# A change to a kernel

A Trainium2 kernel in raw Bass. Each change is traced through the code before it is run; then its result is given, and at the end why.

## The inputs

The reference program's inputs, by name, type and shape:

~~~text
x: float32 [8, 112, 256]
ctx_1024: float32 [8, 375, 256]
condB_tau: float32 [8]
fside_BxS2_0: float32 [8, 375]
condB_pt: float32 [8]
_lenS2: int32 [8]
L0_xcond_Wq: float32 [256, 256]
L0_xcond_bq: float32 [256]
L0_xcond_Wk: float32 [256, 256]
L0_xcond_bk: float32 [256]
L0_xcond_Wv: float32 [256, 256]
L0_xcond_bv: float32 [256]
L0_xcond_Wo: float32 [256, 256]
L0_xcond_bo: float32 [256]
L0_ffn_w1: float32 [1024, 256]
L0_ffn_conv_w: float32 [1024, 1, 3]
L0_ffn_conv_b: float32 [1024]
L0_ffn_w2: float32 [256, 1024]
L1_xcond_W_a: float32 [256, 256]
L1_xcond_W_c: float32 [256, 512]
L1_ffn_W1: float32 [8, 256, 1024]
L1_ffn_b1: float32 [8, 1024]
L1_ffn_W2: float32 [8, 1024, 256]
L1_ffn_b2: float32 [8, 256]
L1_ffn_Wr: float32 [256, 8]
L1_ffn_br: float32 [8]
~~~

## The kernel

This version passes the check below. Parts that the changes do not touch are left out, as marked.

~~~python
import concourse.bass as bass
from concourse import mybir
from contextlib import ExitStack, nullcontext
def pixart_block(nc, A, out):
    fp32 = mybir.dt.float32
    bf16 = mybir.dt.bfloat16
    i32 = mybir.dt.int32
    ALU = mybir.AluOpType
    ACT = mybir.ActivationFunctionType
    X = mybir.AxisListType.X
    B, T, D = A["x"].shape
    L = A["ctx_1024"].shape[1]
    NH, DK = 16, 16
    KT = 3
    LT = L // KT
    DC = D // 128
    HM = NH // DC
    HG = 4
    NG = NH // HG
    F0 = A["L0_ffn_w1"].shape[0]
# ... lines 21 to 27 stand in the diff
    TERMS = [(0, 0), (0, 1), (0, 2), (1, 0), (1, 1), (2, 0)]
    KS = 16 * len(TERMS)
    KD = KS + 3
    KX = KD + 3
    MAGIC = 12582912.0
    EPS = 1e-5
    QMAX = 127.0
    ctx = ExitStack()
    with ctx:
        def sb(name, shape, dt=fp32):
            return ctx.enter_context(nc.sbuf_tensor(name, shape, dt))
        def sem(name):
            return ctx.enter_context(nc.semaphore(name))
        def dram(name, shape, dt=fp32):
            return nc.dram_tensor(name, shape, dt).ap()
        d_k = [dram(f"d_k{i}", [DC, 3, 128, L], bf16) for i in range(2)]
        d_q = [dram(f"d_q{i}", [DC, 3, 128, T], bf16) for i in range(2)]
        d_nm = [dram(f"d_nm{i}", [3 * NH, T], bf16) for i in range(2)]
        d_delta = dram("d_delta", [B, 3, L], bf16)
        d_mask = dram("d_mask", [B, 3 * L])
        d_x3 = dram("d_x3", [B, T, D])
        d_xn3 = dram("d_xn3", [B, T, D])
        d_eb = dram("d_eb", [3, NE, FB], bf16)
        XW = 2 * D + 2
        d_xs = dram("d_xs", [NB * 128, XW])
        EW = DC * F1 + M1 * D
        W = sb("W", [128, NE, EW])
        late = W[:, :, :].rearrange("p e n -> p (e n)")
        LATE0 = 3 * EW
        taken = [LATE0]
        def carve(words):
            a = taken[0]
            taken[0] += words
            assert taken[0] <= (NE - 1) * EW
            return late[:, a:a + words]
        kst = [carve(NH * L // 2).bitcast(bf16).rearrange("p (h l) -> p h l", h=NH) for _ in range(2)]
        qst = [carve(NH * T // 2).bitcast(bf16).rearrange("p (h t) -> p h t", h=NH) for _ in range(2)]
        pexp = [carve(KT * HG * T).rearrange("p (k n) -> p k n", k=KT) for _ in range(2)]
        vaug = [carve(KT * NH * 32).rearrange("p (k h c) -> p k h c", k=KT, h=NH) for _ in range(2)]
        kf = carve(DC * L).rearrange("p (m l) -> p m l", m=DC)
        kr = carve(DC * L).rearrange("p (m l) -> p m l", m=DC)
        kt3 = carve(3 * DC * L // 2).bitcast(bf16).rearrange("p (m t l) -> p m t l", t=3, m=DC)
        st3 = W[:, NE - 1, :]
        nat_qkv = st3[:, 0:3 * 512].rearrange("p (w m d) -> p w m d", w=3, m=DC)
        nat_o = st3[:, 1536:2048].rearrange("p (m d) -> p m d", m=DC)
        nat_c = st3[:, 2048:3072].rearrange("p (m d) -> p m d", m=DC)
        nat_f = [W[:, 2, i * 2048:(i + 1) * 2048] for i in range(2)]
# ... lines 75 to 84 stand in the diff
        w1T = sb("w1T", [128, DC, F0], bf16)
        w2T = sb("w2T", [128, M0, D], bf16)
        bq = sb("bq", [128, DC])
        bk4 = sb("bk4", [128, DC])
        bv = sb("bv", [128, DC])
        bo_b = sb("bo_b", [T, D])
        br_b = sb("br_b", [T, NE])
        cw = sb("cw", [128, M0, 3])
        cb = sb("cb", [128, M0])
        idf = sb("idf", [128, 128])
        idb = sb("idb", [128, 128], bf16)
# ... lines 96 to 101 stand in the diff
        prep8 = spare[:, 0:12 * L].bitcast(fp32).rearrange("p (k l) -> p k l", k=6)
        prepb = spare[:, 12 * L:15 * L].rearrange("p (k l) -> p k l", k=3)
        prepi = sb("prepi", [B, 1], i32)
        prepc = sb("prepc", [B, 5])
        HOLD = 12752
        hold = sb("hold", [128, HOLD])
        used = [0]
        def hb(rows, *dims, dt=fp32):
            n = 1
            for d in dims:
                n *= d
            words = n if dt == fp32 else (n + 1) // 2
            a = used[0]
            used[0] += words
            assert used[0] <= HOLD, used[0]
            v = hold[0:rows, a:a + words]
            if dt != fp32:
                v = v.bitcast(dt)
            if len(dims) == 2:
                v = v.rearrange("p (a b) -> p a b", a=dims[0])
            if len(dims) == 3:
                v = v.rearrange("p (a b c) -> p a b c", a=dims[0], b=dims[1])
            return v
        cx = hb(LT, KT, D)
        xn0 = hb(T, D)
# ... lines 127 to 146 left out
        zero = hb(128, D + 1)
        x3 = zero[0:T, 0:D]
        xm = hb(T, D)
        ebn = hold[0:NE, used[0]:used[0] + FB]
        msk = hb(T, 3, L)
        al = hb(T, L)
        alT = hb(LT, KT, T)
        xn2T = hb(128, DC, T)
        tT = hb(128, DC, T)
        cT = hb(128, DC, T)
        thx = hb(T, D)
        scr = hb(T, L)
        big = W[:, NE - 1, :]
        hs = big[:, 0:M0 * (T + 2)].rearrange("p (m t) -> p m t", m=M0)
        yc = big[:, 1024:1024 + M0 * T].rearrange("p (m t) -> p m t", m=M0)
        th = big[:, 2048:2048 + M0 * T].rearrange("p (m t) -> p m t", m=M0)
        hq = big[:, 3072:3072 + M0 * T // 2].bitcast(bf16).rearrange("p (m t) -> p m t", m=M0)
        stB = big[:, 1920:1920 + T]
        dg = big[0:T, 2944:2944 + T]
        used[0] = 0
        xall = hb(T, B, XW)
        w8 = hb(T, B, NE)
        thr, cmp1 = (hb(128, NE, NB - NE + 1) for _ in range(2))
        jix = hb(128, NB, NE - 1)
        earlier = hb(128, NE, NE)
# ... lines 172 to 179 stand in the diff
        oh, m_d3, m_e3, base = (hb(T, B, NE) for _ in range(4))
        ohb = hb(T, B, NE, dt=bf16)
        cmp2 = hb(128, NB, NE - 1)
        cmp3 = hb(128, NE, NE)
        nblk, bs = (hb(128, NE) for _ in range(2))
        ebj = hb(128, NB + 1)
        ebi = hb(1, NB + 1).bitcast(i32)
        sel = hb(3 * NE, NB)
        rid = hb(128, 4)
        tid = hb(128, 4).bitcast(i32)
        selx = w1T[0:3 * NE, :, :].rearrange("p k f -> p (k f)")[:, 0:NB * 128].rearrange("p (j c) -> p j c", j=NB)
        ebt = w2T[0:3 * NE, :, :].rearrange("p m d -> p (m d)")[:, 0:FB]
        lgall = sb("lgall", [T, B, NE])
        tau = sb("tau", [128, B])
        mx = sb("mx", [T, NH])
        rs = sb("rs", [T, NH])
        nr = sb("nr", [T, NH])
        nm = sb("nm", [T, 3, NH], bf16)
        nmT = sb("nmT", [3 * NH, T], bf16)
        bst = sb("bst", [T, 4, 6])
        mv = sb("mv", [T, 4, 2])
        ve = sb("ve", [T, 4])
        rstd = sb("rstd", [T, 4])
        tiny = sb("tiny", [T, 16])
        brow = kf[0:1].rearrange("o m l -> o (m l)")[:, 0:2 * D].rearrange("o (w d) -> o w d", w=2)
        bperm = kr[0:1].rearrange("o m l -> o (m l)")[:, 0:2 * D].rearrange("o (w d) -> o w d", w=2)
        mi = sb("mi", [T, B], i32)
        m_g = sb("m_g", [T, 8, B])
        tri = sb("tri", [T, T], bf16)[:, :]
        ps = ctx.enter_context(nc.psum_tensor("ps", [128, 8, 512], fp32))
        pS = [ps[:, i, :] for i in range(3)]
        pU = ps[:, 3, :]
        pO = ps[:, 4, :]
        pAB = ps[:, 5:7, :]
        pC = ps[:, 7, :]
        pCb = pC.bitcast(bf16)
        pOb = pO.bitcast(bf16)
        alT_ps = sem("alT_ps")
        alT_sb = sem("alT_sb")
        al_ready = sem("al_ready")
# ... lines 220 to 225 stand in the diff
        bo_made = sem("bo_made")
        wscl_made = sem("wscl_made")
        win_loaded = sem("win_loaded")
        tr_w = sem("tr_w")
        qkvT_sb = sem("qkvT_sb")
        qkv_loaded = sem("qkv_loaded")
        mask_written = sem("mask_written")
        mask_made = sem("mask_made")
        f_loaded = sem("f_loaded")
        eb_step = sem("eb_step")
        delta_written = sem("delta_written")
        delta_made = sem("delta_made")
        co_loaded = sem("co_loaded")
        bk4_made = sem("bk4_made")
        bperm_made = sem("bperm_made")
        c_ps = sem("c_ps")
        c_sb = sem("c_sb")
        cnt_ps = sem("cnt_ps")
        const_loaded = sem("const_loaded")
        cxT_ps = sem("cxT_ps")
        cxT_sb = sem("cxT_sb")
        cx_loaded = sem("cx_loaded")
        cxt_loaded = sem("cxt_loaded")
        dg2_ps = sem("dg2_ps")
        dg2_ready = sem("dg2_ready")
        dve_step = sem("dve_step")
        e_ready = sem("e_ready")
        eb_loaded = sem("eb_loaded")
        eb_made = sem("eb_made")
        eb_written = sem("eb_written")
        ebt_loaded = sem("ebt_loaded")
        exp_done = sem("exp_done")
        f_ps = sem("f_ps")
        g_made = sem("g_made")
# ... lines 260 to 267 stand in the diff
        idents = sem("idents")
        iota_made = sem("iota_made")
        k_evac = sem("k_evac")
        k_ps = sem("k_ps")
        k_written = sem("k_written")
        kh_made = sem("kh_made")
        km_made = sem("km_made")
        kr_made = sem("kr_made")
        kst_loaded = sem("kst_loaded")
        kt3_ready = sem("kt3_ready")
        lg_ready = sem("lg_ready")
        m_d = sem("m_d")
        m_e = sem("m_e")
        m_iota = sem("m_iota")
        m_oh = sem("m_oh")
        m_slots = sem("m_slots")
        msk_loaded = sem("msk_loaded")
        mx_done = sem("mx_done")
        mx_loaded = sem("mx_loaded")
        nmT_ps = sem("nmT_ps")
        nmT_sb = sem("nmT_sb")
        nm_loaded = sem("nm_loaded")
        nm_ready = sem("nm_ready")
        nm_written = sem("nm_written")
        o_evac = sem("o_evac")
# ... lines 293 to 323 left out
        w_loaded = sem("w_loaded")
# ... lines 325 to 344 left out
        xn3_stored = sem("xn3_stored")
# ... lines 346 to 348 left out
        y_ps = sem("y_ps")
# ... lines 350 to 359 left out
        def blocks(eng):
            return eng.value_load(ebi[0:1, NB:NB + 1], min_val=SURE, max_val=NB)
# ... lines 362 to 369 left out
        def _(sp):
            def rows(b):
                if b >= 1:
                    sp.wait_ge(cxT_ps, b)
                sp.dma_start(cx[:, :, :], A["ctx_1024"][b].rearrange("(k p) d -> p k d", p=LT)).then_inc(cx_loaded, 16)
# ... lines 375 to 378 left out
                sp.dma_start(x0[b % 2][:, :], A["x"][b]).then_inc(x_loaded, 16)
# ... lines 380 to 397 left out
            def p_stackq(b):
# ... lines 399 to 402 left out
                for r, (tq, _) in enumerate(TERMS):
# ... lines 404 to 412 left out
            def u_cx(b):
                if b >= 1:
                    sp.wait_ge(c_ps, b)
                sp.dma_start(cx_t[:, :, :], A["ctx_1024"][b].rearrange("(k p) d -> p k d", p=LT)).then_inc(cxt_loaded, 16)
# ... lines 417 to 424 left out
            def store(b):
# ... lines 426 to 428 left out
                sp.dma_start(d_xn3[b], xm[:, :]).then_inc(xn3_stored, 16)
# ... lines 430 to 448 left out
            sp.dma_start(prep8[:, 0, :], A["fside_BxS2_0"]).then_inc(prep_loaded, 16)
            for i, n in ((1, "Wk"), (0, "Wq"), (2, "Wv")):
                sp.dma_start(nat_qkv[:, i], A[f"L0_xcond_{n}"].rearrange("(m p) d -> p m d", p=128)).then_inc(qkv_loaded, 16)
            rows(0)
            sp.dma_start(prepc[:, 0:1], A["condB_pt"].unsqueeze(1)).then_inc(win_loaded, 16)
            sp.dma_start(prepi[:, :], A["_lenS2"].unsqueeze(1)).then_inc(win_loaded, 16)
            sp.dma_start(nat_f[0].rearrange("p (m d) -> p m d", m=M0), A["L0_ffn_w1"].rearrange("(m p) d -> p m d", p=128)).then_inc(f_loaded, 16)
            sp.dma_start(nat_f[1].rearrange("p (m d) -> p m d", m=DC), A["L0_ffn_w2"].rearrange("(m p) d -> p m d", p=128)).then_inc(f_loaded, 16)
            sp.dma_start(nat_o, A["L0_xcond_Wo"].rearrange("(m p) d -> p m d", p=128)).then_inc(co_loaded, 16)
            sp.dma_start(nat_c, A["L1_xcond_W_c"].rearrange("(m p) d -> p m d", p=128)).then_inc(co_loaded, 16)
# ... lines 459 to 474 left out
            sp.dma_start(ebt, d_eb.rearrange("t e f -> (t e) f")).then_inc(ebt_loaded, 16)
            sp.wait_ge(x3_stored, 16 * (B - 1))
            sp.wait_ge(xn3_stored, 16 * (B - 1))
# ... lines 478 to 482 left out
            sp.wait_ge(xn3_stored, 16 * B)
# ... lines 484 to 493 left out
        def _(pe):
            def mm(o, l, r, start, stop):
                return pe.matmul(o, lhsT=l, rhs=r, start=start, stop=stop, skip_group_check=True)
            def tr(o, i, ident):
                n = i.shape[0]
                return pe.transpose(o, i, ident[0:n, 0:n])
            pe.wait_ge(idents, 1)
            pe.wait_ge(qkv_loaded, 16 * 3)
            for w in (1, 0, 2):
                for m in range(DC):
                    for k in range(DC):
                        a = (k * DC + m) * 128
                        last = tr(ps[:, w, a:a + 128], nat_qkv[:, w, m, k * 128:k * 128 + 128], idf)
                last.then_inc(tr_qkv, 1)
            pe.wait_ge(bperm_made, 1)
            for w in range(2):
                for m in range(DC):
                    last = mm(pO[:, 2 * w + m:2 * w + m + 1], bperm[0:1, w, 128 * m:128 * m + 128], onesf[0:1, 0:1],
# ... lines 512 to 514 left out
            def w_sum(b):
                if b == 0:
                    pe.wait_ge(wsum_made, 2)
                    mm(pU[:, 0:2], onesf[:, :], wsum[:, :], True, True).then_inc(prep_ps, 1)
            @batch
            def w_bo(b):
                if b == 0:
                    pe.wait_ge(const_loaded, 16 * 8)
                    pe.wait_ge(w_evac, 7)
                    for k in range(DC):
                        last = mm(pU[0:T, 0:D], bv[:, k:k + 1].to_broadcast([128, T]), WoT[:, k, :], k == 0, k == DC - 1)
                    last.then_inc(prep_ps, 1)
            @batch
            def w_tr(b, n):
                if b == 0:
# ... lines 530 to 541 left out
                    for m in range(DC):
                        if n < 2:
                            for k in range(2):
                                last = tr(bank[:, k * D + m * 128:k * D + m * 128 + 128],
                                          nat_c[:, m, (2 * n + k) * 128:(2 * n + k) * 128 + 128], idf)
                        elif n == 2:
                            for k in range(DC):
                                last = tr(bank[:, k * D + m * 128:k * D + m * 128 + 128], nat_o[:, m, k * 128:k * 128 + 128], idf)
                        elif n < 5:
                            for t in range(m * M0 // 2, (m + 1) * M0 // 2):
                                a = t * D + (n - 3) * 128
                                last = tr(bankb[:, t * 128:t * 128 + 128], qw_b[0][:, a:a + 128], idb)
                        else:
                            for t in range(4):
                                a = m * F0 + (4 * (n - 5) + t) * 128
                                last = tr(bankb[:, t * D + m * 128:t * D + m * 128 + 128], qw_b[1][:, a:a + 128], idb)
                    last.then_inc(tr_w, 1)
            @batch
            def p_cxT(b):
# ... lines 561 to 568 left out
                for k in range(DC):
                    for t in range(KT):
                        last = tr(pAB[:, k, LT * t:LT * t + LT], cx[:, t, 128 * k:128 * k + 128], idf)
                last.then_inc(cxT_ps, 1)
                pe.wait_ge(xn0_ready, b + 1)
                for k in range(DC):
                    last = tr(pAB[:, k, 384:384 + T], xn0[:, 128 * k:128 * k + 128], idf)
                last.then_inc(xn0T_ps, 1)
            @batch
            def p_k(b):
                pe.wait_ge(cxT_sb, b + 1)
                pe.wait_ge(xn0T_sb, b + 1)
                for m in range(DC):
                    for k in range(DC):
                        last = mm(pAB[:, m, 0:L], WkT[:, k, m, :], cxT[b % 3][:, k, :], k == 0, k == DC - 1)
                last.then_inc(k_ps, 1)
            @batch
            def p_vq(b):
                pe.wait_ge(k_evac, b + 1)
                for t in range(KT):
                    for k in range(DC):
                        last = mm(pAB[0:LT, t // 2, (t % 2) * D:(t % 2) * D + D], cxT[b % 3][:, k, LT * t:LT * t + LT],
                                  WvT[:, k, :], k == 0, k == DC - 1)
                last.then_inc(v_ps, 1)
                for m in range(DC):
                    for k in range(DC):
                        last = mm(pAB[:, 1, D + T * m:D + T * m + T], WqT[:, k, m, :], xn0T[:, k, :], k == 0, k == DC - 1)
                last.then_inc(q_ps, 1)
            @batch
            def a_scores(b, h):
# ... lines 599 to 605 left out
                mm(pS[h % 3][0:T, 0:L], qst[b % 2][0:KD, h, :], kst[b % 2][0:KD, h, :], True, True).then_inc(s_ps, 1)
            @batch
            def a_max(b):
# ... lines 609 to 611 left out
                tr(pOb[0:3 * NH, 0:T], nm[:, :, :].rearrange("p t h -> p (t h)"), idb).then_inc(nmT_ps, 1)
            @batch
            def a_scoresT(b, g):
                if g == 0:
                    pe.wait_ge(nm_loaded, 16 * (b + 1))
                for t in range(KT):
# ... lines 618 to 620 left out
                    for j in range(HG):
                        last = mm(pS[n % 3][0:LT, T * j:T * j + T], kst[b % 2][0:KX, HG * g + j, LT * t:LT * t + LT],
# ... lines 623 to 625 left out
            def a_pv(b, g):
# ... lines 627 to 630 left out
                for t in range(KT):
                    for j in range(HG):
                        last = mm(pO[32 * j:32 * j + 32, T * g:T * g + T], vaug[b % 2][0:LT, t, HG * g + j, :],
# ... lines 634 to 636 left out
            def t_oT(b):
# ... lines 638 to 642 left out
                for g in range(NG):
                    last = tr(pC[0:T, 128 * g:128 * g + 128], osb[:, T * g:T * g + T], idf)
                last.then_inc(oT_ps, 1)
            @batch
            def t_onT(b):
                pe.wait_ge(on_ready, b + 1)
                for k in range(DC):
                    last = tr(pC[:, T * k:T * k + T], on[:, 128 * k:128 * k + 128], idf)
                last.then_inc(onT_ps, 1)
            @batch
            def t_oproj(b):
                pe.wait_ge(onT_sb, b + 1)
                for k in range(DC):
                    last = mm(pC[0:T, 0:D], onT[:, k, :], WoT[:, k, :], k == 0, k == DC - 1)
                last.then_inc(oproj_ps, 1)
            @batch
            def t_xqT(b):
                pe.wait_ge(xq_ready, b + 1)
                for k in range(DC):
                    tr(pCb[:, T * k:T * k + T], xq[:, 128 * k:128 * k + 128], idb)
                mm(pC[:, 128:128 + T], onesf[0:T, :], dg[:, :], True, True).then_inc(xqT_ps, 1)
            @batch
            def t_h(b, half):
# ... lines 666 to 668 left out
                for m in range(M0 // 2):
                    for k in range(DC):
                        f = (half * M0 // 2 + m) * 128
                        last = mm(pC[:, T * m:T * m + T], w1T[:, k, f:f + 128], xqT[:, k, :], k == 0, k == DC - 1)
                last.then_inc(h_ps, 1)
            @batch
            def t_amcT(b):
                pe.wait_ge(amc_ready, b + 1)
                tr(pC[0:T, 0:128], amc[:, :], idf).then_inc(amcT_ps, 1)
            @batch
            def t_dg2(b):
                pe.wait_ge(dg2_ready, b + 1)
                mm(pC[:, 128:128 + T], onesf[0:T, :], dg[:, :], True, True).then_inc(dg2_ps, 1)
            @batch
            def t_down(b):
                pe.wait_ge(hq_ready, b + 1)
                for m in range(M0):
                    last = mm(pC[0:T, 0:D], hq[:, m, :], w2T[:, m, :], m == 0, m == M0 - 1)
                last.then_inc(f_ps, 1)
            @batch
            def u_xn2T(b):
# ... lines 690 to 694 left out
                for k in range(DC):
                    last = tr(pU[:, T * k:T * k + T], xm[:, 128 * k:128 * k + 128], idf)
                last.then_inc(xn2T_ps, 1)
            @batch
            def u_t(b):
# ... lines 700 to 702 left out
                for m in range(DC):
                    for k in range(DC):
                        last = mm(pU[:, T * m:T * m + T], Wa[:, k, 128 * m:128 * m + 128], xn2T[:, k, :], k == 0, k == DC - 1)
                last.then_inc(t_ps, 1)
            @batch
            def u_sc(b):
                pe.wait_ge(t_sb, b + 1)
                for k in range(DC):
                    last = mm(pU[0:T, 0:L], tT[:, k, :], cxT[b % 3][:, k, :], k == 0, k == DC - 1)
                last.then_inc(sc_ps, 1)
            @batch
            def u_alT(b):
                pe.wait_ge(al_ready, b + 1)
                for t in range(KT):
                    last = tr(pU[0:LT, T * t:T * t + T], al[:, LT * t:LT * t + LT], idf)
                last.then_inc(alT_ps, 1)
            @batch
            def u_c(b):
                pe.wait_ge(alT_sb, b + 1)
                pe.wait_ge(cxt_loaded, 16 * (b + 1))
                for m in range(DC):
                    for t in range(KT):
                        last = mm(pU[:, T * m:T * m + T], cx_t[:, t, 128 * m:128 * m + 128], alT[:, t, :], t == 0, t == KT - 1)
                last.then_inc(c_ps, 1)
            @batch
            def u_wc(b):
                pe.wait_ge(c_sb, b + 1)
                for k in range(2 * DC):
                    last = mm(pU[0:T, 0:D], cT[:, k, :] if k < DC else xn2T[:, k - DC, :], WcT[:, k, :],
# ... lines 732 to 734 left out
            def u_router(b):
                pe.wait_ge(xn3_ready, b + 1)
                pe.wait_ge(thx_ready, b + 1)
                for k in range(DC):
                    last = tr(pU[:, T * k:T * k + T], xm[:, 128 * k:128 * k + 128], idf)
                last.then_inc(xn3T_ps, 1)
                pe.wait_ge(xn3T_sb, b + 1)
                for k in range(DC):
                    last = mm(pU[0:T, 256:256 + NE], cT[:, k, :], Wr[:, k, :], k == 0, k == DC - 1)
# ... lines 744 to 786 left out
                a_scoresT(i - 1, 1)
                a_pv(i - 1, 0)
                a_scoresT(i - 1, 2)
                t_dg2(i - 2)
                a_pv(i - 1, 1)
                w_tr(i, 2)
                u_router(i - 3)
                w_tr(i, 3)
                w_tr(i, 4)
            pe.wait_ge(filled, 1)
            pe.wait_ge(m_oh, 1)
            pe.wait_ge(x2_ready, B)
            mm(pC[0:T, 0:B * NE], tri[0:T, 0:T], ohb.rearrange("t b e -> t (b e)"), True, False)
            for b in range(B - 1):
                n = B - 1 - b
                mm(pC[0:T, (b + 1) * NE:B * NE], onesb[0:T, 0:T], ohb[:, b:b + 1, :].to_broadcast([T, n, NE]), False, n == 1)
            for b in range(B):
                last = mm(pC[:, B * NE:B * NE + NE], onesb[0:T, :], ohb[:, b, :], b == 0, b == B - 1)
            last.then_inc(cnt_ps, 1)
            pe.wait_ge(m_slots, 1)
            def e_xT(j):
                pe.wait_ge(xs_loaded[j % 4], 16 * (j // 4 + 1))
                if j >= 1:
                    pe.wait_ge(xT_sb, j)
                for k in range(DC):
# ... lines 812 to 844 stand in the diff
                return pe.value_load(ebi[0:1, j:j + 1], min_val=0, max_val=NE - 1)
            e_xT(0)
            pe.wait_ge(sel_ready, 1)
            pe.wait_ge(ebt_loaded, 16)
            pe.wait_ge(w_loaded, 16 * 2 * NE)
            total = blocks(pe)
            e_up(0)
            e_xT(1)
            for j in range(NB):
                if j + 1 < NB:
                    with filled_block(pe, total, j + 1):
                        e_up(j + 1)
# ... lines 857 to 863 stand in the diff
            def copy(dst, src):
                return act.activation(dst, src, ACT.Copy)
            def load_expert(e):
                act.dma_start(W[:, e, 0:DC * F1].rearrange("p (k f) -> p k f", k=DC),
# ... lines 868 to 875 stand in the diff
                act.wait_ge(tr_qkv, n + 1)
                for k in range(DC):
                    last = copy(dst[:, k, :, :].rearrange("p m (d h) -> p m d h", h=HM),
                                ps[:, w, k * D:k * D + D].rearrange("p (m h d) -> p m d h", m=DC, h=HM))
                last.then_inc(qkvT_sb, 1)
            act.wait_ge(tr_qkv, 3)
            copy(WvT[:, :, :].rearrange("p k d -> p (k d)"), ps[:, 2, :]).then_inc(qkvT_sb, 1)
            act.dma_start(tau[:, :], A["condB_tau"].partition_broadcast(128)).then_inc(const_loaded, 16)
            act.dma_start(bv[:, :], A["L0_xcond_bv"].rearrange("(k p) -> p k", p=128),
                          allow_slow_non_contiguous=True).then_inc(const_loaded, 16)
            act.dma_start(bo_b[:, :], A["L0_xcond_bo"].partition_broadcast(T)).then_inc(const_loaded, 16)
            act.dma_start(br_b[:, :], A["L1_ffn_br"].partition_broadcast(T)).then_inc(const_loaded, 16)
            act.dma_start(cw[:, :, :], A["L0_ffn_conv_w"].rearrange("(m p) o j -> p m (o j)", p=128)).then_inc(const_loaded, 16)
            act.dma_start(cb[:, :], A["L0_ffn_conv_b"].rearrange("(m p) -> p m", p=128),
# ... lines 890 to 895 stand in the diff
                    act.wait_ge(mask_made, 1)
                    act.activation(prep8[:, 5, :], prep8[:, 2, :], ACT.Exp, scale=-1.0 / 128.0).then_inc(gauss_made, 1)
            @batch
            def w_sb(b, n):
                if b == 0:
                    act.wait_ge(tr_w, n + 1)
                    bank = (pC, pU)[n % 2]
                    if n < 2:
                        dst = WcT[:, 2 * n:2 * n + 2, :].rearrange("p k d -> p (k d)")
                    elif n == 2:
                        dst = WoT[:, :, :].rearrange("p k d -> p (k d)")
                    elif n < 5:
                        dst = w1T[:, n - 3, :]
                    else:
                        dst = w2T[:, 4 * (n - 5):4 * (n - 5) + 4, :].rearrange("p m d -> p (m d)")
                    copy(dst, bank if n < 3 else bank.bitcast(bf16)).then_inc(w_evac, 1)
            @batch
            def w_early(b):
                if b < 3:
                    if b == 0:
                        act.wait_ge(w_evac, 7)
                        act.wait_ge(eb_written, 16)
                    load_expert(b)
            @batch
            def w_late(b):
# ... lines 921 to 931 left out
            def p_cxT(b):
# ... lines 933 to 936 left out
                copy(cxT[b % 3][:, :, :], pAB[:, :, 0:L]).then_inc(cxT_sb, 1)
                if b >= 1:
                    act.wait_ge(q_ps, b)
                copy(xn0T[:, :, :], pAB[:, :, 384:384 + T]).then_inc(xn0T_sb, 1)
            @batch
            def p_kf(b):
# ... lines 943 to 947 left out
                for m in range(DC):
                    last = act.activation(kf[:, m, :], pAB[:, m, 0:L], ACT.Identity, bias=bk4[:, m:m + 1], scale=0.25)
# ... lines 950 to 959 left out
            def p_v(b):
# ... lines 961 to 966 left out
                for t in range(KT):
                    last = copy(vaug[b % 2][0:LT, t, :, 0:DK],
                                pAB[0:LT, t // 2, (t % 2) * D:(t % 2) * D + D].rearrange("p (h c) -> p h c", c=DK))
# ... lines 970 to 989 left out
            def t_osb(b):
# ... lines 991 to 993 left out
                copy(osb[:, :], pO[:, 0:HG * T]).then_inc(o_evac, 1)
# ... lines 995 to 1010 left out
            def t_center(b, half):
# ... lines 1012 to 1016 left out
                for m in range(half * M0 // 2, (half + 1) * M0 // 2):
                    last = act.activation(yc[:, m, :], hs[:, m, 1:1 + T], ACT.Identity, bias=cb[:, m:m + 1], scale=cw[:, m, 1:2])
                last.then_inc(yc_done, 1)
            @batch
            def t_tanh(b, half):
# ... lines 1022 to 1024 left out
                ms = slice(half * M0 // 2, (half + 1) * M0 // 2)
# ... lines 1026 to 1039 left out
            def u_e(b):
# ... lines 1041 to 1043 left out
                act.activation(al[:, :], scr, ACT.Exp, bias=tiny[:, 8:9], accum_out=tiny[:, 9:10]).then_inc(e_ready, 1)
# ... lines 1045 to 1075 left out
                w_early(i - 2)
                w_late(i - 2)
                p_cxT(i)
                u_e(i - 3)
                p_kf(i)
                p_km(i)
                t_xqT(i - 2)
                u_alT(i - 3)
                w_gauss(i)
                t_center(i - 2, 0)
                t_center(i - 2, 1)
                u_c(i - 3)
                t_tanh(i - 2, 0)
                t_tanh(i - 2, 1)
                u_thx(i - 3)
                a_exp(i - 1, 0)
                a_exp(i - 1, 1)
                p_v(i)
                p_qh(i)
                w_sb(i, 0)
                u_router(i - 3)
                p_qm(i)
                a_exp(i - 1, 2)
                a_exp(i - 1, 3)
                w_sb(i, 1)
                u_xn2T(i - 2)
# ... lines 1102 to 1116 stand in the diff
            pool.memset(idb[:, :], 0.0)
            pool.memset(onesf[:, :], 1.0)
            pool.memset(onesb[:, :], 1.0)
            pool.memset(tri, 1.0)
            pool.memset(expo[:, :], -0.5).then_inc(ones_made, 1)
            pool.iota(prep8[:, 1, :], [[1, L]], base=0, channel_multiplier=0, allow_small_or_imprecise_dtypes=True)\
                .then_inc(iota_made, 1)
            pool.wait_ge(ones_made, 1)
            for m in (idf, idb):
                last = pool.affine_select(out=m[:, :], in_=m[:, :], compare_op=ALU.not_equal, fill=1.0, base=0,
                                          pattern=[[-1, 128]], channel_multiplier=1)
            last.then_inc(idents, 1)
            pool.affine_select(out=tri, in_=tri, compare_op=ALU.is_gt, fill=0.0, base=0,
                               pattern=[[1, T]], channel_multiplier=-1).then_inc(filled, 1)
            @batch
            def w_fill(b, n):
                if b == 0:
                    pool.wait_ge(filled, n)
                    if n == 1:
                        pool.wait_ge(ln_rstd[0], 1)
                        for i in range(2):
                            pool.memset(kst[i][96:128, :, :], 1.0)
                            last = pool.memset(qst[i][96:128, :, :], 1.0)
                    if n == 2:
                        for i in range(2):
                            last = pool.memset(vaug[i][:, :, :, :], 1.0)
                    if n == 3:
                        last = pool.memset(zero, 0.0)
                    last.then_inc(filled, 1)
                    pool.wait_ge(filled, n + 1)
            @batch
# ... lines 1148 to 1154 stand in the diff
                        pool.tensor_tensor(ebn, ebn, eb3[:, 0, :], ALU.subtract).then_inc(eb_step, 1)
                    if n == 2:
                        pool.wait_ge(eb_step, 2)
                        pool.tensor_copy(eb3[:, 1, :], ebn).then_inc(eb_step, 1)
                    if n == 3:
                        pool.wait_ge(eb_step, 3)
                        pool.tensor_tensor(eb3[:, 2, :], ebn, eb3[:, 1, :], ALU.subtract).then_inc(eb_made, 1)
            @batch
            def rstd_of(b, which):
                pool.wait_ge(ln_in[which], b + 1)
                pool.tensor_tensor(rstd[:, which:which + 1], ve[:, which:which + 1], expo[0:T, :], ALU.pow)\
                    .then_inc(ln_rstd[which], 1)
            @batch
            def p_kr(b):
                pool.wait_ge(kh_made, b + 1)
                if b >= 1:
                    pool.wait_ge(km_made, b)
                pool.tensor_tensor(kr, kf, kt3[:, :, 0, :], ALU.subtract).then_inc(kr_made, 1)
            @batch
            def p_kl(b):
                pool.wait_ge(km_made, b + 1)
                pool.tensor_tensor(kt3[:, :, 2, :], kr, kt3[:, :, 1, :], ALU.subtract).then_inc(kt3_ready, 1)
            @batch
            def p_qr(b):
                pool.wait_ge(qh_made, b + 1)
# ... lines 1180 to 1229 left out
            for b in range(B):
                pool.indirect_dma_start(d_xs, bass.IndirectOffsetOnAxis(ap=mi[:, b:b + 1], axis=0), xall[:, b, :], None)\
# ... lines 1232 to 1234 left out
            for j in range(NB):
                with filled_block(pool, total, j):
                    pool.wait_ge(y_sb, j + 1)
                    pool.indirect_dma_start(out.rearrange("b t d -> (b t) d"),
                                            bass.IndirectOffsetOnAxis(ap=tid[:, j % 4:j % 4 + 1], axis=0),
# ... lines 1240 to 1243 left out
        def _(dve):
# ... lines 1245 to 1263 left out
            dve.tensor_copy(bq[:, :], pO[:, 0:2])
            ts(bk4[:, :], pO[:, 2:4], 0.25, None, ALU.mult, ALU.bypass).then_inc(bk4_made, 1)
# ... lines 1266 to 1321 left out
            def p_q(b):
# ... lines 1323 to 1327 left out
                for m in range(DC):
                    last = ts(qf[:, m, :], pAB[:, 1, D + T * m:D + T * m + T], bq[:, m:m + 1], tau[:, b:b + 1],
# ... lines 1330 to 1374 left out
            def t_xq(b):
# ... lines 1376 to 1386 left out
                ts(dg[:, :], idf[0:T, 0:T], tiny[:, 1:2], None, ALU.mult, ALU.bypass).then_inc(xq_ready, 1)
# ... lines 1388 to 1410 left out
            def t_silu(b, half):
                dve.wait_ge(th_ready, 2 * b + half + 1)
                ms = slice(half * M0 // 2, (half + 1) * M0 // 2)
# ... lines 1414 to 1422 left out
            def t_q2(b):
# ... lines 1424 to 1426 left out
                ts(dg[:, :], idf[0:T, 0:T], tiny[:, 10:11], None, ALU.mult, ALU.bypass).then_inc(dg2_ready, 1)
# ... lines 1428 to 1446 left out
            def u_ln(b):
                if b >= 1:
                    dve.wait_ge(xn3T_ps, b)
                    dve.wait_ge(xn3_stored, 16 * b)
# ... lines 1451 to 1536 left out
            step(dve.tensor_reduce(m_g[:, 0, :], lgall[:, :, :], X, ALU.max))
            step(tt(oh, lgall[:, :, :], bc(m_g[:, 0, :]), ALU.is_equal))
            step(tt(oh, oh, w8, ALU.mult))
            step(dve.tensor_reduce(m_g[:, 1, :], oh, X, ALU.max))
            step(tt(oh, oh, bc(m_g[:, 1, :]), ALU.is_equal))
            dve.tensor_copy(ohb, oh).then_inc(m_oh, 1)
            tt(m_d3, lgall[:, :, :], bc(m_g[:, 0, :]), ALU.subtract).then_inc(m_d, 1)
            dve.wait_ge(cnt_ps, 1)
            step(tt(cmp1, pC[:, B * NE:B * NE + NE].unsqueeze(2).to_broadcast([128, NE, NB - NE + 1]), thr, ALU.is_gt))
            step(dve.tensor_reduce(nblk, cmp1, X, ALU.add))
            step(tt(cmp3, earlier, nblk.unsqueeze(1).to_broadcast([128, NE, NE]), ALU.mult))
            step(dve.tensor_reduce(bs, cmp3, X, ALU.add))
            step(dve.scalar_tensor_tensor(base, bs[0:T, :].unsqueeze(1).to_broadcast([T, B, NE]), 128.0,
                                          pC[0:T, 0:B * NE].rearrange("p (b e) -> p b e", e=NE), ALU.mult, ALU.add))
            step(tt(base, base, oh, ALU.mult))
            step(dve.tensor_reduce(m_g[:, 4, :], base, X, ALU.add))
            step(dve.tensor_copy(mi[:, :], m_g[:, 4, :]))
            dve.wait_ge(m_e, 1)
            step(dve.tensor_reduce(m_g[:, 2, :], m_e3, X, ALU.add))
            dve.reciprocal(xall[:, :, XW - 2], m_g[:, 2, :]).then_inc(m_slots, 1)
            step(tt(cmp2, jix, bs[:, 1:NE].unsqueeze(1).to_broadcast([128, NB, NE - 1]), ALU.is_ge))
            tt(ebj[:, NB:NB + 1], bs[:, NE - 1:NE], nblk[:, NE - 1:NE], ALU.add)
            step(dve.tensor_reduce(ebj[:, 0:NB], cmp2, X, ALU.add))
            dve.tensor_copy(ebi[:, :], ebj[0:1, :])
            step(ts(sel, ebj[0:3 * NE, 0:NB], erow, None, ALU.is_equal, ALU.bypass))
            dve.tensor_copy(selx, sel.unsqueeze(2).to_broadcast([3 * NE, NB, 128])).then_inc(sel_ready, 1)
# ... lines 1563 to 1581 stand in the diff
                    dve.wait_ge(y_stored, 16 * (j - 1))
# ... lines 1583 to 1602 stand in the diff
    import concourse.bacc as _bacc
    from concourse import mybir as _mybir
    from concourse.bass_utils import run_bass_kernel_spmd as _run
    nc = _bacc.Bacc("TRN2", target_bir_lowering=False, num_devices=1)
    arrays, aps = {}, {}
    for name in _INS:
# ... lines 1609 to 1614 stand in the diff
    return r.results[0]["out_x"]
~~~

## The check

Each version is built for the chip and then run in the instruction-level simulator with its race detector on. The run must end, and the outputs must be finite and agree with the reference within bounds. A version can fail by a data race, a semaphore race, a deadlock, NaN or inf, wrong values, a read of memory that it has not written, or a refusal by the build. The simulator fills memory that was never written with NaN and refuses most reads of bytes that still belong to an earlier tile.

## Change 1, to the kernel above

~~~diff
--- before.py
+++ after.py
@@ -21,7 +21,7 @@
     M0 = F0 // 128
     NE, _, F1 = A["L1_ffn_W1"].shape
     M1 = F1 // 128
-    FB = F1 + D
+    FB = D
     NT = B * T
     NB = NT // 128 + NE - 1
     SURE = -(-NT // 128)
@@ -75,10 +75,9 @@
         qw_a = [W[:, 1, i * 2048:(i + 1) * 2048] for i in range(2)]
         qw_b = [W[:, 0, i * 1024:(i + 1) * 1024].bitcast(bf16) for i in range(2)]
         eb3 = W[0:NE, 0, 2048:2048 + 3 * FB // 2].bitcast(bf16).rearrange("e (t f) -> e t f", t=3)
-        WqT = sb("WqT", [128, DC, DC, 128])
-        WkT = sb("WkT", [128, DC, DC, 128])
-        WvT = sb("WvT", [128, DC, D])
-        WoT = sb("WoT", [128, DC, D])
+        proj = sb("proj", [128, DC * F1])
+        WqT, WkT = (proj[:, i * 512:(i + 1) * 512].rearrange("p (k m d) -> p k m d", k=DC, m=DC) for i in range(2))
+        WvT, WoT = (proj[:, i * 512:(i + 1) * 512].rearrange("p (k d) -> p k d", k=DC) for i in (2, 3))
         WcT = sb("WcT", [128, 2 * DC, D])
         Wa = sb("Wa", [128, DC, D])
         Wr = sb("Wr", [128, DC, NE])
@@ -96,6 +95,7 @@
         onesf = sb("onesf", [128, 128])
         onesb = sb("onesb", [128, 128], bf16)
         expo = sb("expo", [128, 1])
+        b1T = sb("b1T", [128, NE * M1])
         wsum = sb("wsum", [128, 2])
         wscl = sb("wscl", [128, 2, 2])
         spare = kst[1][0:B].rearrange("p h l -> p (h l)")
@@ -172,8 +172,8 @@
         ecol = hb(3 * NE, 1)
         erow = hb(3 * NE, 1)
         assert used[0] <= FREE
-        hx = hb(128, 2, F1)
         hxT = hb(128, 2, M1, 128)
+        w1st = [hb(128, DC * F1), proj[:, :]]
         xsb = hb(128, 4, XW)
         xsT = hb(128, 2, DC, 128)
         ysb = hb(128, 2, D)
@@ -220,6 +220,8 @@
         amcT_ps = sem("amcT_ps")
         amc_ready = sem("amc_ready")
         bias_loaded = sem("bias_loaded")
+        b1_loaded = sem("b1_loaded")
+        w1_staged = sem("w1_staged")
         qr_made = sem("qr_made")
         qm_made = sem("qm_made")
         qh_made = sem("qh_made")
@@ -260,8 +262,6 @@
         gauss_made = sem("gauss_made")
         gelu_done = sem("gelu_done")
         h1_ps = sem("h1_ps")
-        hT_ps = sem("hT_ps")
-        hT_sb = sem("hT_sb")
         h_evac = sem("h_evac")
         h_ps = sem("h_ps")
         hq_ready = sem("hq_ready")
@@ -812,33 +812,22 @@
                     last = tr(pC[:, 128 * k:128 * k + 128], xsb[:, j % 4, 128 * k:128 * k + 128], idf)
                 last.then_inc(xT_ps, 1)
             def e_up(j):
-                e = expert(j)
                 pe.wait_ge(xT_sb, j + 1)
+                pe.wait_ge(w1_staged, j + 1)
                 if j >= 2:
-                    pe.wait_ge(gelu_done, 2 * (j - 1))
-                for n in range(F1 // 512):
-                    o = ps[:, 2 * (j % 2) + n, :]
-                    mm(o, selx[:, j, :], ebt[:, 512 * n:512 * n + 512], True, False)
+                    pe.wait_ge(gelu_done, M1 * (j - 1))
+                for f in range(M1):
+                    o = ps[:, 2 * (j % 2) + f // 4, 128 * (f % 4):128 * (f % 4) + 128]
                     for k in range(DC):
-                        last = mm(o, xsT[:, j % 2, k, :], late[:, bass.ds(e * EW + k * F1 + 512 * n, 512)], False, k == DC - 1)
+                        last = mm(o, w1st[j % 2][:, k * F1 + 128 * f:k * F1 + 128 * f + 128], xsT[:, j % 2, k, :], k == 0, k == DC - 1)
                     last.then_inc(h1_ps, 1)
-            def e_hT(j):
-                for n in range(2):
-                    pe.wait_ge(gelu_done, 2 * j + n + 1)
-                    if j >= 1:
-                        pe.wait_ge(hT_sb, 2 * (j - 1) + n + 1)
-                    for f in range(M1 // 2):
-                        g = n * M1 // 2 + f
-                        last = tr(pAB[:, n, 128 * f:128 * f + 128], hx[:, j % 2, 128 * g:128 * g + 128], idf)
-                    last.then_inc(hT_ps, 1)
             def e_down(j):
                 e = expert(j)
                 if j >= 1:
                     pe.wait_ge(y_sb, j)
-                mm(pO[:, 0:D], selx[:, j, :], ebt[:, F1:FB], True, False)
+                mm(pO[:, 0:D], selx[:, j, :], ebt, True, False)
                 for f in range(M1):
-                    if f % 4 == 0:
-                        pe.wait_ge(hT_sb, 2 * j + f // 4 + 1)
+                    pe.wait_ge(gelu_done, M1 * j + f + 1)
                     last = mm(pO[:, 0:D], hxT[:, j % 2, f, :], late[:, bass.ds(e * EW + DC * F1 + f * D, D)], False, f == M1 - 1)
                 last.then_inc(y_ps, 1)
             def expert(j):
@@ -857,7 +846,6 @@
                         if j + 2 < NB:
                             e_xT(j + 2)
                 with filled_block(pe, total, j):
-                    e_hT(j)
                     e_down(j)
         @block.scalar
         def _(act):
@@ -868,8 +856,7 @@
                               A["L1_ffn_W1"][e].rearrange("(k p) f -> p k f", p=128)).then_inc(w_loaded, 16)
                 act.dma_start(W[:, e, DC * F1:EW].rearrange("p (m d) -> p m d", m=M1),
                               A["L1_ffn_W2"][e].rearrange("(m p) d -> p m d", p=128)).then_inc(w_loaded, 16)
-            for i, (n, cols) in enumerate((("L1_ffn_b1", slice(0, F1)), ("L1_ffn_b2", slice(F1, FB)))):
-                act.dma_start(ebn[:, cols], A[n]).then_inc(eb_loaded, 16)
+            act.dma_start(ebn, A["L1_ffn_b2"]).then_inc(eb_loaded, 16)
             act.dma_start(brow[0:1, 0], A["L0_xcond_bq"].unsqueeze(0)).then_inc(bias_loaded, 16)
             act.dma_start(brow[0:1, 1], A["L0_xcond_bk"].unsqueeze(0)).then_inc(bias_loaded, 16)
             for n, (w, dst) in enumerate(((1, WkT), (0, WqT))):
@@ -890,6 +877,7 @@
                           allow_slow_non_contiguous=True).then_inc(const_loaded, 16)
             act.dma_start(Wa[:, :, :], A["L1_xcond_W_a"].rearrange("(m p) d -> p m d", p=128)).then_inc(const_loaded, 16)
             act.dma_start(Wr[:, :, :], A["L1_ffn_Wr"].rearrange("(m p) d -> p m d", p=128)).then_inc(const_loaded, 16)
+            act.dma_start(b1T[:, :], A["L1_ffn_b1T"]).then_inc(b1_loaded, 16)
             @batch
             def w_gauss(b):
                 if b == 0:
@@ -1102,15 +1090,17 @@
             act.wait_ge(m_d, 1)
             act.activation(m_e3, m_d3, ACT.Exp).then_inc(m_e, 1)
             act.wait_ge(sel_ready, 1)
+            act.wait_ge(b1_loaded, 16)
             total = blocks(act)
             for j in range(NB):
                 with filled_block(act, total, j):
-                    for n in range(2):
-                        act.wait_ge(h1_ps, 2 * j + n + 1)
-                        if j >= 2:
-                            act.wait_ge(hT_ps, 2 * (j - 2) + n + 1)
-                        act.activation(hx[:, j % 2, 512 * n:512 * n + 512], ps[:, 2 * (j % 2) + n, :], ACT.Gelu)\
-                           .then_inc(gelu_done, 1)
+                    e = act.value_load(ebi[0:1, j:j + 1], min_val=0, max_val=NE - 1)
+                    if j >= 2:
+                        act.wait_ge(y_ps, j - 1)
+                    for f in range(M1):
+                        act.wait_ge(h1_ps, M1 * j + f + 1)
+                        act.activation(hxT[:, j % 2, f, :], ps[:, 2 * (j % 2) + f // 4, 128 * (f % 4):128 * (f % 4) + 128],
+                                       ACT.Gelu, bias=b1T[:, bass.ds(e * M1 + f, 1)]).then_inc(gelu_done, 1)
         @block.gpsimd
         def _(pool):
             pool.memset(idf[:, :], 0.0)
@@ -1148,7 +1138,7 @@
             def w_eb(b, n):
                 if b == 0:
                     if n == 0:
-                        pool.wait_ge(eb_loaded, 32)
+                        pool.wait_ge(eb_loaded, 16)
                         pool.tensor_copy(eb3[:, 0, :], ebn).then_inc(eb_step, 1)
                     if n == 1:
                         pool.wait_ge(eb_step, 1)
@@ -1563,19 +1553,17 @@
             def e_xT(j):
                 dve.wait_ge(xT_ps, j + 1)
                 if j >= 2:
-                    dve.wait_ge(h1_ps, 2 * (j - 1))
+                    dve.wait_ge(h1_ps, M1 * (j - 1))
                 dve.tensor_copy(xsT[:, j % 2], pC[:, 0:D].rearrange("p (k t) -> p k t", k=DC)).then_inc(xT_sb, 1)
+            def e_stage(j):
+                e = dve.value_load(ebi[0:1, j:j + 1], min_val=0, max_val=NE - 1)
+                if j >= 2:
+                    dve.wait_ge(h1_ps, M1 * (j - 1))
+                dve.tensor_copy(w1st[j % 2], late[:, bass.ds(e * EW, DC * F1)]).then_inc(w1_staged, 1)
             def e_tokens(j):
                 dve.wait_ge(xs_loaded[j % 4], 16 * (j // 4 + 1))
                 step(ts(rid[:, j % 4:j % 4 + 1], xsb[:, j % 4, XW - 1:XW], -1.0, float(NT), ALU.mult, ALU.add))
                 dve.tensor_copy(tid[:, j % 4:j % 4 + 1], rid[:, j % 4:j % 4 + 1])
-            def e_hT(j):
-                for n in range(2):
-                    dve.wait_ge(hT_ps, 2 * j + n + 1)
-                    if j >= 2:
-                        dve.wait_ge(y_ps, j - 1)
-                    dve.tensor_copy(hxT[:, j % 2, 4 * n:4 * n + 4, :].rearrange("p f t -> p (f t)"), pAB[:, n, :])\
-                       .then_inc(hT_sb, 1)
             def e_y(j):
                 dve.wait_ge(y_ps, j + 1)
                 if j >= 2:
@@ -1583,20 +1571,24 @@
                 dve.scalar_tensor_tensor(ysb[:, j % 2, :], pO[:, 0:D], xsb[:, j % 4, XW - 2:XW - 1], xsb[:, j % 4, D:2 * D],
                                          ALU.mult, ALU.add).then_inc(y_sb, 1)
             dve.wait_ge(sel_ready, 1)
+            dve.wait_ge(w_loaded, 16 * 2 * NE)
+            dve.wait_ge(xn3_stored, 16 * B)
+            e_stage(0)
+            e_stage(1)
             e_xT(0)
             e_xT(1)
             total = blocks(dve)
             for j in range(NB):
                 if j + 2 < NB:
                     with filled_block(dve, total, j + 1):
+                        e_stage(j + 2)
                         e_xT(j + 2)
                 with filled_block(dve, total, j):
                     e_tokens(j)
-                    e_hT(j)
                     e_y(j)
 _INS = ['x', 'ctx_1024', 'condB_tau', 'fside_BxS2_0', 'condB_pt', '_lenS2', 'L0_xcond_Wq', 'L0_xcond_bq', 'L0_xcond_Wk',
         'L0_xcond_bk', 'L0_xcond_Wv', 'L0_xcond_bv', 'L0_xcond_Wo', 'L0_xcond_bo', 'L0_ffn_w1', 'L0_ffn_conv_w',
-        'L0_ffn_conv_b', 'L0_ffn_w2', 'L1_xcond_W_a', 'L1_xcond_W_c', 'L1_ffn_W1', 'L1_ffn_b1', 'L1_ffn_W2', 'L1_ffn_b2',
+        'L0_ffn_conv_b', 'L0_ffn_w2', 'L1_xcond_W_a', 'L1_xcond_W_c', 'L1_ffn_W1', 'L1_ffn_W2', 'L1_ffn_b2',
         'L1_ffn_Wr', 'L1_ffn_br']
 def kernel(**inputs):
     import numpy as _np
@@ -1609,6 +1601,9 @@
         a = _np.ascontiguousarray(inputs[name])
         arrays[f"in_{name}"] = a
         aps[name] = nc.dram_tensor(f"in_{name}", a.shape, _mybir.dt.from_np(a.dtype), kind="ExternalInput").ap()
+    b1T = _np.ascontiguousarray(_np.asarray(inputs["L1_ffn_b1"]).reshape(8, 8, 128).transpose(2, 0, 1).reshape(128, 64))
+    arrays["in_L1_ffn_b1T"] = b1T
+    aps["L1_ffn_b1T"] = nc.dram_tensor("in_L1_ffn_b1T", b1T.shape, _mybir.dt.float32, kind="ExternalInput").ap()
     out = nc.dram_tensor("out_x", inputs["x"].shape, _mybir.dt.float32, kind="ExternalOutput").ap()
     pixart_block(nc, aps, out)
     r = _run(nc, [arrays], core_ids=[0])
~~~

### Trace

1. Hunks in order.
 - `FB` goes from F1 + D to D. This shrinks `d_eb`, `ebn`, `eb3` and `ebt`.
 - `WqT/WkT/WvT/WoT` become views of one `proj` tile of DC*F1 words.
 - `b1T` [128, NE*M1] is new.
 - `hx` goes, and `w1st = [hb(128, DC * F1), proj]` arrives after `hxT`.
 - Semaphores `b1_loaded` and `w1_staged` are added. `hT_ps` and `hT_sb` are removed.
 - PE: `e_up` writes M1 column slices of banks 2*(j%2) and 2*(j%2)+1. `e_hT` is removed, and `e_down` waits on `gelu_done`.
 - ACT: one bias load, the `b1T` load, and eight Gelu instructions per block from PSUM into `hxT`.
 - Pool: `eb_loaded` is waited at 16.
 - DVE: `e_stage` is added, `e_hT` is removed, and two waits are added before the loop.
 - Host: `b1T` is built and passed.

2. Sizes. NH = 16, DK = 16 and `st3` widths of 512 per weight give D = 256 and DC = 2. The host reshape (8, 8, 128) gives NE = 8, M1 = 8 and F1 = 1024. `proj` is 2048 words, and the four old tiles were 512 words each, so that total is unchanged. `hx` was 2*1024 = 2048 words and `w1st[0]` is 2*1024 = 2048, so `hold` use is unchanged. `b1T` adds 64 words, 256 bytes per partition. The growth is small.

3. Bias path. `ebn` is now [8, 256] and receives one DMA, so `eb_loaded` reaches 16, which Pool waits for. `eb3` covers 384 words, or 768 bf16, split as 3 by 256. `ebt` is 24 rows by 256, and `e_down` uses it whole with `selx[:, j, :]`. Each dimension agrees. `b1T[p, e*8+f]` is b1[e, f*128+p] by the transpose (2, 0, 1). The output partition of slice f is hidden unit 128f+p, so the per-partition ACT bias is right. ACT waits `b1_loaded` at 16 before its first use. The Trainium skill allows a [128,1] pointer operand as the bias.

4. Matmul operands. `lhsT` is `w1st[j % 2][:, k*1024+128f : +128]`, with contraction rows on partitions and 128 hidden units as columns. `rhs` is `xsT[:, j % 2, k, :]`, [128, 128 tokens]. The output is hidden by token, exactly the layout that `hxT[:, j % 2, f, :]` needs as `lhsT` in `e_down`. Could start=True on slice f+1 spoil slice f? It clears the bits of the bank, not its data, and slice f has already ended its k loop. The values stand.

5. `w1st` order.
 - `e_stage(0)` and `e_stage(1)` bring `w1_staged` to 1 and 2. PE's `e_up(0)` waits 1 and `e_up(1)` waits 2.
 - `e_stage(2)` waits `h1_ps` >= 8, all eight slices of block 0, before rewriting slot 0.
 - A middle trip, j = 5: the stage waits 32, all of blocks 0 to 3, so slot 1 is free of block 3.
 - The last trip, j = NB-1, follows the same formula, and `e_stage(j + 2)` sits under the same guard as `e_xT(j + 2)`.
 - The source `late` is read after `w_loaded` reaches 16*2*NE, the full total.
 - The expert index comes from `ebi`, which DVE wrote before its `step` on `sel` and before `sel_ready`.

6. Are the old users of the staged bytes finished? `proj` is read by PE matmuls in the batches. DVE has waited `cnt_ps`, issued after all of them, and PE matmuls complete in program order. `w1st[0]` lies in `hold` over earlier-phase buffers. ACT's batches precede `m_e`, which DVE has waited. DVE also waits `xn3_stored` at 16*B. Whether the last `x3` store reads bytes beneath `w1st[0]` depends on `FREE` and on lines left out, so no verdict rests on it.

7. `hxT` order. ACT block j >= 2 waits `y_ps` >= j-1, so `e_down(j-2)` is finished with the slot. `e_down(j)` waits `gelu_done` >= 8j+f+1 before reading slice f. For j = 0 that is 1 to 8, and for j = 3 it is 25 to 32. The counts match eight increments per block.

8. Deadlock check. PE runs `e_up(0)`, `e_xT(1)`, `e_up(1)`, `e_xT(2)`, `e_down(0)`, `e_up(2)`. `e_up(2)` needs `gelu_done` >= 8, and ACT block 0 needs only `h1_ps` 1 to 8. ACT block 2 needs `y_ps` >= 1 from `e_down(0)`, which PE issues before `e_up(2)`. DVE's stage 2 needs `h1_ps` >= 8. No cycle appears.

9. PSUM banks in one block. PE:
 `o = ps[:, 2 * (j % 2) + f // 4, 128 * (f % 4):...]` with `last.then_inc(h1_ps, 1)` per f. ACT:
 `act.wait_ge(h1_ps, M1 * j + f + 1)`, then it reads the same slice.
 At j = 0, f = 0, PE writes bank 0 columns 0 to 127 and raises `h1_ps` to 1. PE goes straight on to f = 1, bank 0 columns 128 to 255, with no wait inside the f loop. ACT at count 1 starts reading bank 0 columns 0 to 127, all 128 partitions. Does anything order that read against the f = 1 write? `e_up`'s only wait on `gelu_done` is before the loop, and for block j it concerns block j-2. Nothing orders them.

10. Is disjointness of columns enough? The Trainium skill's PSUM page says a TensorE write and a ScalarE read in one bank and one 32-partition quadrant collide even at disjoint columns. The hardware reports an error and readers get wrong data. Here all four quadrants are shared. The same pairing arises for f = 1, 2 and for f = 4, 5, 6 in bank 1, and in banks 2 and 3 for odd j. The removed code raised `h1_ps` once per whole bank, so Gelu on bank 0 met PE only in bank 1. That separation is gone.

11. Across blocks, ACT on banks 0 and 1 runs beside `e_up(j+1)` on banks 2 and 3, and `e_up(j+2)` waits for eight Gelus of block j. `pO` and `pC` keep their `y_sb` and `xT_sb` waits. Only the intra-bank overlap stays open.

12. Weighing. Values, counts, sizes and slot reuse agree where printed. The unordered pair of PE writing slice f+1 and ACT reading slice f in one bank occurs from the first expert block on any schedule where ACT is ready. It would be met as a PSUM bank conflict, reported as a data race. The remaining doubt is whether the detector judges by bank or by bytes. The forecast is a failure at that conflict.

Verdict before the run: it fails with a data race (chance of passing: 27 in 100).

### Result

The version failed with a data race.

~~~text
PsumBankConflict: PSUM bank conflict (core 0): Activation READ(ps) and the earlier PE WRITE(ps) both use PSUM bank 0, partitions 0-31, and nothing orders them: the earlier instruction is PE instruction #1665 and engine Activation is only synchronized with PE instructions through #1659.
Prior Instruction I-2633 :  PE Matmult out=[dt.float32@ps_set+384:[[4096, 128], [1, 128]]] in=[dt.float32@hold_set+10732:[[12752, 128], [1, 128]], dt.float32@hold_set+7908:[[12752, 128], [1, 128]]] start_tensor_calc=False stop_tensor_calc=True tile_size=(128, 128) tile_position=(0, 0)  update:S[h1_ps]++1
Current Instruction I-5019 : ACT Activation out=[dt.float32@hold_set+4452:[[12752, 128], [1, 128]]] in=[dt.float32@ps_set:[[4096, 128], [1, 128]], dt.float32@b1T_set:R[Activation_tmp_5017][[64, 128], [1, 1]], 1, 0] func=ActivationFunctionType.Gelu  update:S[gelu_done]++1
~~~

## Trying a fix

Steps 9 and 10 found it: Activation's Gelu reads `ps_set` columns 0 to 127 while PE's write at `ps_set+384`, slice f = 3 of bank 0, is unordered (#1665 against #1659). Each Gelu must wait for its bank's fourth `h1_ps` increment.

~~~diff
--- before.py
+++ after.py
@@ -1099,5 +1099,5 @@
                         act.wait_ge(y_ps, j - 1)
                     for f in range(M1):
-                        act.wait_ge(h1_ps, M1 * j + f + 1)
+                        act.wait_ge(h1_ps, M1 * j + 4 * (f // 4) + 4)
                         act.activation(hxT[:, j % 2, f, :], ps[:, 2 * (j % 2) + f // 4, 128 * (f % 4):128 * (f % 4) + 128],
                                        ACT.Gelu, bias=b1T[:, bass.ds(e * M1 + f, 1)]).then_inc(gelu_done, 1)
~~~

Slices 0 to 3 now wait for 8j + 4 and slices 4 to 7 for 8j + 8, so PE has left a bank before Activation reads it. PE's wait on `gelu_done` before reusing the pair covers the other direction. PE reaches both counts without needing Gelu of block j, so no cycle arises, and no space changes. The remaining risk is a fault in later blocks or in values that the early stop hid. Chance of passing: 85 in 100.

The patched version passed the check.

The run confirms that `M1 * j + 4 * (f // 4) + 4` puts every write that one block's `e_up` makes to a bank before Activation's first read of that block's slices there, and that no other fault stops the check; the patched version was not run on a chip. The patch cures the fault. It gives up the overlap of a Gelu with PE's later slices of the same bank. The wait repeated in the other slices of a bank adds no further order.

## Why change 1 failed

The deciding rule is in the message and on the Trainium skill's PSUM page: two engines may not use one PSUM bank in the same 32-partition quadrant unordered, even at disjoint columns. Before the change, `h1_ps` rose once per whole bank and ACT waited for that bank's count. On a chip the overlap would do harm: the page describes a `PSUM_COLLISION` error and mostly wrong data for the reader.

The trace in hindsight. The forecast was right. Steps 9 and 10 decided it, with the pair and the rule correctly named. The message reports the write of f = 3, where step 9 named f = 1; both are unordered against the f = 0 read.

Step 10 has a false aside: "Gelu on bank 0 met PE only in bank 1". In the removed code PE could go on past bank 1 to `pC` in bank 7, to the preceding block's work in banks 4 to 6 and to the next block's banks 2 and 3, though not back to bank 0.

The result settles step 12's doubt, by bank or by bytes: the two column ranges are disjoint, yet the pair was refused. Step 6 left the bytes beneath `w1st[0]` open on lines left out; the patched version passes in the simulator with that layout unchanged.

To carry over. When a change splits one PSUM bank into slices and signals each slice separately, check whether the producer engine can still write that bank, in the same 32-partition quadrant, while the consumer engine reads an earlier slice; disjoint columns do not separate them.
